# A change to a kernel

A Trainium2 kernel in raw Bass. Each change is traced through the code before it is run; then its result is given, and at the end why.

## The inputs

From the reference program:

~~~python
kernel_name = 'mk_adj_resnorm_d1_adj_r2_fb550d'
_drawn_inputs = setup_inputs
def setup_inputs(seed: int=0):
    np.random.seed(seed)
    _w = jnp.asarray
    def _rec_inputs():
        import jax
        import jax.numpy as jnp
        _gk = jax.random.key(seed)
        x = 7.22e-05 + 1 * jax.random.normal(jax.random.fold_in(_gk, 1), (2048, 512), jnp.float32)
        _w = (1.0 + jnp.arange(2048, dtype=jnp.float32)) ** (-0.5)
        _w = _w / _w.mean()
        _pij = jnp.clip(0.000976562 * _w[:, None] * _w[None, :], 0.0, 1.0)
        _a = jax.random.uniform(jax.random.fold_in(_gk, 2), (2048, 2048)) < _pij
        _a = jnp.logical_or(_a, jnp.swapaxes(_a, -1, -2))
        _a = jnp.logical_or(_a, jnp.eye(2048, dtype=bool))
        _af = _a.astype(jnp.float32)
        _d = jnp.maximum(_af.sum(-1), 1.0) ** (-0.5)
        _af = _af * _d[..., :, None] * _d[..., None, :]
        adj = _af
        return (x, adj)
    x, adj = _rec_inputs()
    def _L0_gnn_setup():
        import jax, jax.numpy as jnp
        import numpy as np
        N = 4096
        D = 512
        def adjacent_mat(adj):
            adj = adj + jnp.eye(adj.shape[0], dtype=adj.dtype)
            deg = jnp.sum(adj, axis=1)
            dinv = jnp.where(deg > 0, deg ** (-0.5), 0.0).astype(adj.dtype)
            return dinv[:, None] * adj * dinv[None, :]
        key = jax.random.key(seed)
        k1, k2 = jax.random.split(key)
        x = jax.random.normal(k1, (N, D), dtype=jnp.float32)
        Coefficient2 = 1e-08 * jnp.ones((N, N), dtype=jnp.float32)
        A = jax.random.uniform(k2, (N, N), dtype=jnp.float32)
        return {'x': x, 'Coefficient2': Coefficient2, 'A': A}
    _L0_gnn_all = _L0_gnn_setup()
    _L0_gnn_in = {k: v for k, v in _L0_gnn_all.items() if k in ()}
    del _L0_gnn_all
    return {'x': x, 'adj': adj}
def setup_inputs(seed=0):
    import zlib
    import numpy as np
    out = dict(_drawn_inputs(seed))
    spreads = {}
    factors = {}
    for name, (base, spread) in spreads.items():
        noise = np.random.default_rng([zlib.crc32(name.encode()), seed]).standard_normal(out[name].shape)
        drawn = base * np.exp(spread * noise) if base else spread * noise
        out[name] = jnp.asarray(drawn.astype(out[name].dtype))
    for name, factor in factors.items():
        out[name] = (out[name] * factor).astype(out[name].dtype)
    return out
~~~

## The kernel

This version passes the check below.

~~~python
def build(nc, x, adj, out):
    from contextlib import ExitStack
    import concourse.bass as bass
    from concourse import mybir
    F32, F32R, BF16 = mybir.dt.float32, mybir.dt.float32r, mybir.dt.bfloat16
    ALU = mybir.AluOpType
    ACT = mybir.ActivationFunctionType
    AX = mybir.AxisListType
    P = 128
    N, D = x.shape
    NB = N // P
    G = 4
    NR = NB - G
    CB = 4
    NC = NB // CB
    DEPTH = 4
    LOTS = 6
    FIRST_M, CS_AFTER, CS_MID = 1, 1, 3
    LEFT = [3, 3, 3, 3, 4, 4] + [5] * (NB - 6)
    FIRST_SUM, FIRST_HIGH, FIRST_LOW = {0: (0, 1), 1: (3,)}, {0: (0, 1), 1: (2, 3)}, {1: (1,), 2: (2, 3)}
    U_ORDER = [0, 1, 2, 3, 4, 5, 6, 7, 8, 9, 11, 12, 14, 15, 10, 13]
    U_HIGH = {(14, 0): 2, (14, 1): 2, (15, 0): 2}
    U_EARLY = 2
    U_VECTOR = (7, 9, 11)
    PANEL1_AFTER = 13
    LATE = 4
    EPS = 1e-5
    TINY = 1e-30
    F = 4
    S = 32
    NS = P // S
    NT = NB // NS
    SPAN = N // NS
    a_rows_strips = adj.rearrange("(m u q) (s c) -> m s q u c", u=NS, q=S, c=SPAN)
    a_cols_strips = adj.rearrange("(s t b) (m c) -> m s b t c", s=NS, b=S, c=P)
    a_rows = adj.rearrange("(b p) n -> b p n", p=P)
    a_cols = adj.rearrange("(k p) (m c) -> m p k c", p=P, c=P)
    x_rows = x.rearrange("(b p) d -> b p d", p=P)
    out_rows = out.rearrange("(b p) d -> b p d", p=P)
    ctx = ExitStack()
    with ctx:
        place = [16640]
        def at(name, shape, dt, offset):
            return nc.alloc_sbuf_tensor_at(name, shape, dt, offset=offset)
        def sb(name, shape, dt):
            size = F
            for n in shape[1:]:
                size *= n
            offset = place[0]
            place[0] += -(-size // 32) * 32
            return at(name, shape, dt, offset), offset
        def sem(name):
            return ctx.enter_context(nc.semaphore(name))
        u_hi, u_hi_at = sb("u_hi", [P, NB, D], F32R)
        u_lo, u_lo_at = sb("u_lo", [P, NB, D], F32R)
        u_raw = at("u_raw", [P, NB, D], F32, u_lo_at)
        UT = NB // 2
        un = at("un", [P, 2, D], F32, u_hi_at + UT * D * F)
        un_lo = at("un_lo", [P, 3, D], F32R, u_hi_at + (UT + 2) * D * F)
        un_hi = at("un_hi", [P, 3, D], F32R, u_hi_at + (UT + 5) * D * F)
        z, z_at = sb("z", [P, 2, NB, D], F32R)
        z_hi, z_lo = z[:, 0], z[:, 1]
        z_hi_at, z_lo_at = z_at, z_at + NB * D * F
        w0_hi = at("w0_hi", [P, LOTS, G, P], F32R, z_hi_at)
        w0_lo = at("w0_lo", [P, LOTS, G, P], F32R, z_lo_at)
        x_slots = [at(f"x_slots{h}", [P, 2, D], F32, where + LOTS * G * P * F) for h, where in
                   enumerate((z_hi_at, z_lo_at))]
        x_in = [x_slots[h][:, n] for h in range(2) for n in range(2)]
        rows_x = at("rows_x", [P, DEPTH - 2, NB, P], F32, z_hi_at + NB // 2 * D * F)
        cols_x = at("cols_x", [P, DEPTH - 2, NB, P], F32, z_lo_at + NB // 2 * D * F)
        w_hi, w_hi_at = sb("w_hi", [P, 2, NB, P], F32R)
        w_lo, w_lo_at = sb("w_lo", [P, 2, NB, P], F32R)
        at_first = at("at_first", [P, NB, P], F32, w_lo_at + NB * P * F)
        junk = at("junk", [P, 2, NB, P], BF16, w_hi_at + NB * P * F)
        rows, _ = sb("rows", [P, 2, NB, P], F32)
        cols, _ = sb("cols", [P, 2, NB, P], F32)
        row_strips = [rows[:, h].rearrange("p b c -> p (b c)").rearrange("p (u c) -> p u c", c=SPAN) for h in range(2)]
        col_acc, col_acc_at = sb("col_acc", [P, NB, P], F32)
        z_raw = at("z_raw", [P, 2, 2, D], F32R, col_acc_at)
        x_res = at("x_res", [P, 2, D], F32, col_acc_at)
        y_out = at("y_out", [P, 2, D], F32, col_acc_at + 2 * D * F)
        ident, _ = sb("ident", [P, P], F32)
        ident2, _ = sb("ident2", [P, P], F32)
        ones, _ = sb("ones", [P, 1], F32)
        mhalf, _ = sb("mhalf", [P, 1], F32)
        row_sum, _ = sb("row_sum", [P, 2, NB], F32)
        deg_part, _ = sb("deg_part", [P, NB], F32)
        deg, _ = sb("deg", [P, NB], F32)
        deg_pos, _ = sb("deg_pos", [P, NB], F32)
        deg_safe, _ = sb("deg_safe", [P, NB], F32)
        deg_pow, _ = sb("deg_pow", [P, NB], F32)
        dinv, _ = sb("dinv", [P, NB], F32)
        dinv_half, _ = sb("dinv_half", [P, NB], F32)
        stats, _ = sb("stats", [P, 2, 6], F32)
        mean_var, _ = sb("mean_var", [P, 2, 2], F32)
        var_eps, _ = sb("var_eps", [P, 2], F32)
        rstd, _ = sb("rstd", [P, 2], F32)
        ps = ctx.enter_context(nc.psum_tensor("ps", [P, 8, CB * P], F32))
        acc0 = [ps[:, m] for m in range(G)]
        tp = [ps[:, n].rearrange("p (b c) -> p b c", c=P) for n in (G, G + 1)]
        csum = ps[:, G + 2]
        acc = [ps[:, G + 3], ps[:, G + 2]]
        s_const = sem("constants_made")
        s_ident = sem("ident_made")
        s_rx = [sem(f"row_and_x_loaded{s}") for s in range(4)]
        s_c = [sem(f"col_part_loaded{s}") for s in range(4)]
        s_r0 = [sem(f"row0_half_loaded{h}") for h in range(2)]
        s_c0 = [sem(f"col0_half_loaded{h}") for h in range(2)]
        s_x0 = sem("x0_loaded")
        s_t0 = sem("g0_transposed")
        s_diag0 = sem("g0_diag_added")
        s_add0 = sem("g0_chunk_added")
        s_hi0 = sem("g0_hi_ready")
        s_lo0 = sem("g0_lo_ready")
        s_hiw = sem("g0_mirror_hi_ready")
        s_rsum = sem("row_summed")
        s_cnext = sem("col_acc_next_made")
        s_cmid = sem("col_acc_near_made")
        s_cacc = sem("col_acc_made")
        s_ones = sem("col_sum_in_psum")
        s_dpart = sem("deg_part_made")
        s_deg = sem("deg_made")
        s_safe = sem("deg_safe_made")
        s_pos = sem("deg_pos_made")
        s_pow = sem("deg_pow_made")
        s_dinv = sem("dinv_made")
        s_dhalf = sem("dinv_half_made")
        s_uh = sem("u_hi_ready")
        s_ul = sem("u_lo_ready")
        s_prod = sem("g0_step_done")
        s_used = sem("g0_u_used")
        s_row = [sem(f"row_loaded{s}") for s in range(2)]
        s_col = [sem(f"col_loaded{s}") for s in range(2)]
        s_row2 = [sem(f"row_loaded_again{s}") for s in range(2)]
        s_xres = [sem(f"xres_loaded{s}") for s in range(2)]
        s_out = [sem(f"out_stored{s}") for s in range(2)]
        s_un = sem("u_made")
        s_ustrip = [sem(f"u_in_strips{s}") for s in range(2)]
        s_uhs = sem("u_strips_hi_ready")
        s_uls = sem("u_strips_lo_ready")
        s_ulv = sem("u_strips_lo_ready_v")
        s_zstrip = [sem(f"z_in_strips{s}") for s in range(2)]
        s_at = sem("at_made")
        s_tr = sem("row0_transposed")
        s_evac = sem("row0_copied")
        s_diag = sem("diag_added")
        s_w = sem("w_summed")
        s_hi = sem("hi_ready")
        s_lo = sem("lo_ready")
        s_mm = sem("panel_done")
        s_zh = sem("z_hi_ready")
        s_zl = sem("z_lo_ready")
        s_zlast = sem("z_lo_of_last_ready")
        s_res = sem("residual_added")
        s_stat = sem("stats_made")
        s_var = sem("var_made")
        s_veps = sem("var_eps_made")
        s_rstd = sem("rstd_made")
        s_y = sem("y_normalised")
        block = ctx.enter_context(nc.Block())
        def piece(t, k, b0, b1):
            slot, shift = k % DEPTH, 0
            if k >= NB - DEPTH:
                slot, shift = 2 + k % 2, k - DEPTH * ((k - NB + DEPTH) // 2)
            of = ((rows, cols), (rows_x, cols_x))[slot // 2][t]
            return of[:, slot % 2, b0 - shift:b1 - shift, :]
        def chunks_of(k):
            return [(b, min(b + CB, NB)) for b in range(k, NB, CB)]
        def mirrored(k):
            return NR <= k < NB - 1
        def chunk_at(k):
            return sum(len(chunks_of(j)) + mirrored(j) for j in range(k))
        def chunk_end(k):
            return chunk_at(k) + len(chunks_of(k))
        def row_x_count(k):
            return 32 * (k // 4 + (k % 4 > 0))
        def col_count(k):
            return 16 * (k // 4 + (k % 4 > 0))
        def pieces_of(k):
            cs = chunks_of(k)
            if len(cs) == 1:
                return [(k, NB, chunk_end(k))]
            first = (len(cs) + 1) // 2
            return [(k, cs[first - 1][1], chunk_at(k) + first), (cs[first][0], NB, chunk_end(k))]
        def pieces_end(k):
            return sum(len(pieces_of(j)) for j in range(k + 1))
        HALF = NB // 2
        @block.sync
        def _(sp):
            def load_first():
                for h in range(2):
                    sp.dma_start(rows[:, 0, HALF * h:HALF * h + HALF].rearrange("p b c -> p (b c)"),
                                 a_rows[0, :, HALF * h * P:(HALF * h + HALF) * P]).then_inc(s_r0[h], 16)
                for h in range(2):
                    b = max(1, HALF * h)
                    sp.dma_start(piece(1, 0, b, HALF * h + HALF), a_cols[0, :, b:HALF * h + HALF]).then_inc(s_c0[h], 16)
                sp.dma_start(x_in[0], x_rows[0]).then_inc(s_x0, 16)
            def load_step(k):
                if k >= DEPTH:
                    sp.wait_ge(s_t0, chunk_end(k - DEPTH))
                if DEPTH <= k < NB - DEPTH:
                    sp.wait_ge(s_rsum, pieces_end(k - DEPTH))
                    sp.wait_ge(s_cacc, k - DEPTH + 1)
                    sp.wait_ge(s_lo0, k - DEPTH + 1)
                sp.dma_start(piece(0, k, k, NB).rearrange("p b c -> p (b c)"),
                             a_rows[k, :, k * P:N]).then_inc(s_rx[k % 4], 16)
                if k == DEPTH:
                    sp.wait_ge(s_lo, NC)
                if k < NB - 1:
                    sp.dma_start(piece(1, k, k + 1, NB), a_cols[k, :, k + 1:NB]).then_inc(s_c[k % 4], 16)
                if k >= 4:
                    sp.wait_ge(s_ul, k - 3)
                    sp.wait_ge(s_un, k - 3)
                sp.dma_start(x_in[k % 4], x_rows[k]).then_inc(s_rx[k % 4], 16)
            def place_of(k):
                return S * (k // NT), NS * (k % NT)
            def u_to_strips(k):
                part, tile = place_of(k)
                sp.wait_ge(s_un, k + 1)
                for a in range(NS):
                    sp.dma_start(u_raw[part:part + S, tile + a], un[S * a:S * a + S, k % 2]).then_inc(s_ustrip[k % 2], 16)
            def z_to_strips(n, m):
                part, tile = place_of(m)
                if m < NR:
                    sp.wait_ge(s_zl, m + 1)
                else:
                    sp.wait_ge(s_zlast, m - NR + 1)
                for a in range(NS):
                    sp.dma_start(z[part:part + S, :, tile + a].bitcast(F32), z_raw[S * a:S * a + S, n % 2].bitcast(F32)).then_inc(
                        s_zstrip[n % 2], 16)
            def load_row_strips(m, slot, signal):
                for s in range(NS):
                    sp.dma_start(row_strips[slot][S * s:S * s + S], a_rows_strips[m, s]).then_inc(signal, 16)
            def load_col_strips(p):
                for s in range(NS):
                    sp.dma_start(cols[S * s:S * s + S, p % 2], a_cols_strips[p, s]).then_inc(s_col[p % 2], 16)
            def slot_free(k):
                sp.wait_ge(s_t0, chunk_end(k))
                sp.wait_ge(s_rsum, pieces_end(k))
                sp.wait_ge(s_cacc, k + 1)
                sp.wait_ge(s_lo0, k + 1)
            load_first()
            for k in range(1, NB):
                if k >= LATE:
                    u_to_strips(k - LATE)
                load_step(k)
                if k == PANEL1_AFTER:
                    slot_free(NB - 2 * DEPTH)
                    load_row_strips(1, 0, s_row[0])
                    slot_free(NB - 2 * DEPTH + 1)
                    load_col_strips(1)
                elif k == PANEL1_AFTER + 1:
                    load_col_strips(2)
            for k in range(NB - LATE, NB):
                u_to_strips(k)
            sp.wait_ge(s_at, NC)
            load_row_strips(2, 0, s_row[0])
            made = [0, NR, NR + 1, 1, 2, NR + 2, NR + 3] + list(range(3, NR))
            def next_row(p):
                sp.wait_ge(s_at, NC * p)
                load_row_strips(p + 1, 0, s_row[0])
            def next_col(p):
                sp.wait_ge(s_lo, NC * p + NC)
                load_col_strips(p + 2)
            next_col(1)
            next_row(2)
            for n in range(3):
                z_to_strips(n, made[n])
            next_col(2)
            z_to_strips(3, made[3])
            next_row(3)
            z_to_strips(4, made[4])
            next_col(3)
            z_to_strips(5, made[5])
            next_row(4)
            z_to_strips(6, made[6])
            next_col(4)
            z_to_strips(7, made[7])
            for p in range(5, NR - 1):
                next_row(p)
                if p < NR - 2:
                    next_col(p)
                z_to_strips(p + G - 1, p - 1)
            sp.wait_ge(s_at, NC * (NR - 1))
            load_row_strips(0, 0, s_row2[0])
            sp.wait_ge(s_w, NC * NR)
            load_row_strips(1, 1, s_row2[1])
            z_to_strips(NB - 2, NR - 2)
            z_to_strips(NB - 1, NR - 1)
            sp.wait_ge(s_zstrip[0], 64 * (NB // 2))
            for j in range(2):
                sp.dma_start(x_res[:, j], x_rows[j]).then_inc(s_xres[j], 16)
            def next_panel(q, j):
                sp.wait_ge(s_at, NC * (NR + q))
                load_row_strips(q + 2, j, s_row2[j])
                sp.wait_ge(s_res, q + 1)
                sp.dma_start(x_res[:, j], x_rows[q + 2]).then_inc(s_xres[j], 16)
                store(q, j)
            def store(q, j):
                sp.wait_ge(s_y, q + 1)
                sp.dma_start(out_rows[q], y_out[:, j]).then_inc(s_out[j], 16)
            with sp.Fori(0, NB // 2 - 1) as i:
                for j in range(2):
                    next_panel(2 * i + j, j)
            for j in range(2):
                store(NB - 2 + j, j)
            for j in range(2):
                sp.wait_ge(s_out[j], 16 * (NB // 2))
        @block.gpsimd
        def _(pool):
            nc.gpsimd.memset(ones[:], 1.0).then_inc(s_const, 1)
            nc.gpsimd.memset(ident[:], 0.0).then_inc(s_const, 1)
            nc.gpsimd.memset(ident2[:], 0.0).then_inc(s_const, 1)
            nc.gpsimd.memset(mhalf[:], -0.5).then_inc(s_const, 1)
            nc.gpsimd.memset(col_acc[:], 0.0).then_inc(s_const, 1)
            pool.wait_ge(s_const, 5)
            for t, v in ((ident, 1.0), (ident2, 2.0)):
                nc.gpsimd.affine_select(out=t[:], in_=t[:], compare_op=ALU.not_equal, fill=v, base=0,
                                        pattern=[[-1, P]], channel_multiplier=1).then_inc(s_ident, 1)
            def invert_root(k):
                pool.wait_ge(s_safe, k + 1)
                nc.gpsimd.tensor_tensor(deg_pow[:, k:k + 1], deg_safe[:, k:k + 1], mhalf[:],
                                        ALU.pow).then_inc(s_pow, 1)
                pool.wait_ge(s_pow, k + 1)
                pool.wait_ge(s_pos, k + 1)
                nc.gpsimd.tensor_tensor(dinv[:, k:k + 1], deg_pow[:, k:k + 1], deg_pos[:, k:k + 1],
                                        ALU.mult).then_inc(s_dinv, 1)
            def accumulate(k, b0, b1, chunks, signal):
                pool.wait_ge(s_add0, chunks)
                return nc.gpsimd.tensor_tensor(col_acc[:, b0:b1], col_acc[:, b0:b1], piece(0, k, b0, b1),
                                               ALU.add).then_inc(signal, 1)
            def u_low_strips(n):
                t = U_ORDER[n]
                pool.wait_ge(s_uhs, n + 1)
                nc.gpsimd.tensor_tensor(u_lo[:, t], u_raw[:, t], u_hi[:, t], ALU.subtract).then_inc(s_uls, 1)
            def add_identity(p):
                s, tile = p // NT, NS * (p % NT)
                pool.wait_ge(s_col[p % 2], 64 * ((p + 1) // 2))
                for a in range(NS):
                    diag = cols[:, p % 2, tile + a, S * a:S * a + S]
                    last = nc.gpsimd.tensor_tensor(diag, diag, ident2[:, S * s:S * s + S], ALU.add)
                last.then_inc(s_diag, 1)
            for k in range(NB):
                n = chunk_at(k)
                b = k + 2
                if k < NB - 1:
                    if k >= 1:
                        pool.wait_ge(s_cacc, k)
                    accumulate(k, k + 1, b, n + 1, s_cnext)
                if len(chunks_of(k)) > 2:
                    b = k + 2 * CB
                    accumulate(k, k + 2, b, n + 2, s_cmid)
                invert_root(k)
                if b < NB:
                    accumulate(k, b, NB, chunk_end(k), s_cacc)
                if k == NR + 1:
                    add_identity(1)
                if k == NB - 2:
                    for n in range(U_EARLY):
                        u_low_strips(n)
            for n in range(U_EARLY, NB):
                if n not in U_VECTOR:
                    u_low_strips(n)
                if n == UT:
                    add_identity(2)
            for p in range(3, NR):
                add_identity(p)
            def rstd_of(q, j):
                pool.wait_ge(s_veps, q + 1)
                nc.gpsimd.tensor_tensor(rstd[:, j:j + 1], var_eps[:, j:j + 1], mhalf[:], ALU.pow).then_inc(s_rstd, 1)
            with pool.Fori(0, NB // 2) as i:
                for j in range(2):
                    rstd_of(2 * i + j, j)
        @block.tensor
        def _(pe):
            def passes(out_, hi, lo, mov_hi, mov_lo, first, last):
                nc.tensor.matmul(out_, hi, mov_hi, start=first, stop=False)
                nc.tensor.matmul(out_, hi, mov_lo, start=False, stop=False)
                return nc.tensor.matmul(out_, lo, mov_hi, start=False, stop=last)
            def transposes(bank, src, s):
                for b in range(src.shape[1]):
                    last = nc.tensor.transpose(tp[bank][:, b], src[:, b], ident[:])
                last.then_inc(s, 1)
            def transpose_chunk(k, n, b0, b1):
                if n < 2:
                    pe.wait_ge(s_evac, n + NC - 1)
                else:
                    pe.wait_ge(s_add0, n - 1)
                if k == 0:
                    pe.wait_ge(s_c0[(b1 - 1) // HALF], 16)
                elif b0 == k:
                    pe.wait_ge(s_rx[k % 4], row_x_count(k))
                    if k < NB - 1:
                        pe.wait_ge(s_c[k % 4], col_count(k))
                for b in range(b0, b1):
                    src = piece(0 if b == k else 1, k, b, b + 1)[:, 0]
                    last = nc.tensor.transpose(tp[n % 2][:, b - b0], src, ident[:])
                last.then_inc(s_t0, 1)
            def mirror_step(k):
                n = chunk_end(k)
                pe.wait_ge(s_add0, n)
                transposes(n % 2, piece(0, k, k + 1, NB), s_t0)
            def col_sums(k):
                pe.wait_ge(s_cnext, k)
                pe.wait_ge(s_deg, k)
                nc.tensor.matmul(csum[:, k:k + 1], col_acc[:, k], ones[:], start=True, stop=True).then_inc(s_ones, 1)
            def multiply0(k, m):
                if m == 0:
                    pe.wait_ge(s_ul, k + 1)
                    pe.wait_ge(s_lo0, k + 1)
                    if k > NR:
                        pe.wait_ge(s_add0, chunk_end(k - 1) + 1)
                if m < G:
                    last = passes(acc0[m], w0_hi[:, k % LOTS, m], w0_lo[:, k % LOTS, m], un_hi[:, k % 3], un_lo[:, k % 3],
                                  k == 0, k == NB - 1)
                    if m == G - 1:
                        last.then_inc(s_prod, 1)
                else:
                    pe.wait_ge(s_lo, k // CB + 1)
                    last = passes(acc[0], w_hi[:, 0, k], w_lo[:, 0, k], un_hi[:, k % 3], un_lo[:, k % 3],
                                  k == 0, k == NB - 1)
                    last.then_inc(s_mm if k == NB - 1 else s_used, 1)
            pe.wait_ge(s_ident, 2)
            for c in range(NC):
                pe.wait_ge(s_r0[CB * c // HALF], 16)
                if c >= 2:
                    pe.wait_ge(s_evac, c - 1)
                transposes(c % 2, rows[:, 0, CB * c:CB * c + CB], s_tr)
            left_over = []
            for k in range(NB):
                if k >= 1 and mirrored(k - 1):
                    mirror_step(k - 1)
                for n, (b0, b1) in enumerate(chunks_of(k)):
                    if n >= FIRST_M and left_over:
                        multiply0(*left_over.pop(0))
                    transpose_chunk(k, chunk_at(k) + n, b0, b1)
                    if 1 <= k < NR and n == min(CS_AFTER, len(chunks_of(k)) - 1):
                        col_sums(k)
                if k >= 1:
                    left_over += [(k - 1, m) for m in range(G + 1)]
                while len(left_over) > LEFT[k]:
                    if k >= NR and len(left_over) == LEFT[k] + CS_MID:
                        col_sums(k)
                    multiply0(*left_over.pop(0))
            for k, m in left_over:
                multiply0(k, m)
            for m in range(G + 1):
                multiply0(NB - 1, m)
            def multiply(g, j, mov_hi, mov_lo, tile_ready=lambda n: None, order=range(NB)):
                chunks = 0
                for n, t in enumerate(order):
                    if t // CB >= chunks:
                        chunks = t // CB + 1
                        pe.wait_ge(s_lo, NC * g + chunks)
                    tile_ready(n)
                    last = passes(acc[j], w_hi[:, j, t], w_lo[:, j, t], mov_hi[:, t], mov_lo[:, t],
                                  n == 0, n == NB - 1)
                last.then_inc(s_mm, 1)
            def u_ready(n):
                by_vector = sum(m <= n for m in U_VECTOR)
                if n in U_VECTOR:
                    pe.wait_ge(s_ulv, by_vector)
                else:
                    pe.wait_ge(s_uls, n + 1 - by_vector)
            multiply(1, 1, u_hi, u_lo, u_ready, U_ORDER)
            with pe.Fori(0, NR // 2 - 1) as i:
                for j in range(2):
                    p = 2 * i + 2 + j
                    pe.wait_ge(s_zl, p - 1)
                    multiply(p, j, u_hi, u_lo)
            def z_ready(t):
                if t % NS == 0:
                    n = NB - NT + t // NS
                    for m in (n, n - 1):
                        pe.wait_ge(s_zstrip[m % 2], 64 * (m // 2 + 1))
            pe.wait_ge(s_zl, NR - 1)
            multiply(NR, 0, z_hi, z_lo, z_ready)
            pe.wait_ge(s_zl, NR)
            multiply(NR + 1, 1, z_hi, z_lo)
            with pe.Fori(1, NB // 2) as i:
                for j in range(2):
                    q = 2 * i + j
                    pe.wait_ge(s_res, q - 1)
                    multiply(NR + q, j, z_hi, z_lo)
        @block.scalar
        def _(act):
            for c in range(NC):
                act.wait_ge(s_tr, c + 1)
                nc.scalar.activation(at_first[:, CB * c:CB * c + CB], tp[c % 2], ACT.Copy).then_inc(s_evac, 1)
            def high_first(c):
                act.wait_ge(s_w, c + 1)
                nc.scalar.activation(w_hi[:, 0, CB * c:CB * c + CB], cols[:, 0, CB * c:CB * c + CB],
                                     ACT.Copy).then_inc(s_hi, 1)
            u_tiles = iter(U_ORDER)
            def u_high_strips(count):
                for _ in range(count):
                    t = next(u_tiles)
                    k = NB - NT + t // NS
                    for n in (k, k - 1):
                        act.wait_ge(s_ustrip[n % 2], 64 * (n // 2 + 1))
                    if t >= UT:
                        act.wait_ge(s_ustrip[1], 64 * (NB // 2))
                        last = {11: 14, 14: 14, 12: 15, 15: 15, 10: NB, 13: NB}.get(t)
                        if last == NB:
                            act.wait_ge(s_prod, NB)
                            act.wait_ge(s_mm, 1)
                        elif last:
                            act.wait_ge(s_used, last)
                    nc.scalar.activation(u_hi[:, t], u_raw[:, t], ACT.Copy).then_inc(s_uhs, 1)
            def high1_chunk(p, j, c):
                act.wait_ge(s_w, NC * p + c + 1)
                nc.scalar.activation(w_hi[:, j, CB * c:CB * c + CB], cols[:, j, CB * c:CB * c + CB],
                                     ACT.Copy).then_inc(s_hi, 1)
            def high1(p, j):
                for c in range(NC):
                    high1_chunk(p, j, c)
            for k in range(NB):
                if k >= 1 and mirrored(k - 1):
                    j = k - 1
                    act.wait_ge(s_t0, chunk_end(j) + 1)
                    act.wait_ge(s_prod, NB - LOTS)
                    nc.scalar.activation(w0_hi[:, k % LOTS:k % LOTS + NB - k, j - NR], tp[chunk_end(j) % 2][:, 0:NB - k],
                                         ACT.Copy).then_inc(s_hiw, 1)
                if k >= 2:
                    act.wait_ge(s_rsum, pieces_end(k - 2))
                for t, (b0, b1, chunks) in enumerate(pieces_of(k)):
                    if k < NR:
                        act.wait_ge(s_add0, chunks)
                    else:
                        act.wait_ge(s_diag0, k - NR + 1)
                    nc.scalar.activation(junk[:, k % 2, b0:b1], piece(0, k, b0, b1), ACT.Copy,
                                         accum_out=row_sum[:, t, k:k + 1]).then_inc(s_rsum, 1)
                if k >= LOTS:
                    act.wait_ge(s_prod, k - LOTS + 1)
                b = max(k, NR)
                nc.scalar.activation(w0_hi[:, k % LOTS, b - NR:G], piece(0, k, b, NB), ACT.Copy).then_inc(s_hi0, 1)
                u_high_strips(U_HIGH.get((k, 0), 0))
                if k == NB - 1:
                    high1_chunk(1, 1, 0)
                if k == 0:
                    act.wait_ge(s_x0, 16)
                act.wait_ge(s_dinv, k + 1)
                if k >= 3:
                    act.wait_ge(s_used, k - 2)
                nc.scalar.activation(un_hi[:, k % 3], x_in[k % 4], ACT.Copy, scale=dinv[:, k:k + 1]).then_inc(s_uh, 1)
                if k >= 2:
                    act.wait_ge(s_ustrip[k % 2], 64 * (k // 2))
                nc.scalar.activation(un[:, k % 2], x_in[k % 4], ACT.Copy, scale=dinv[:, k:k + 1]).then_inc(s_un, 1)
                u_high_strips(U_HIGH.get((k, 1), 0))
                for c in FIRST_HIGH.get(k, ()):
                    high_first(c)
            def z_high(n, m, src, j):
                if not isinstance(n, int) or n >= 2:
                    act.wait_ge(s_zstrip[j], 64 * z_round(n))
                nc.scalar.activation(z_raw[:, j, 0], src, ACT.Copy, scale=dinv_half[:, bass.ds(m, 1)]).then_inc(s_zh, 1)
            def z_round(n):
                return n // 2
            u_high_strips(2)
            for c in range(1, NC):
                high1_chunk(1, 1, c)
            u_high_strips(NB - 8)
            act.wait_ge(s_prod, NB)
            act.wait_ge(s_mm, 1)
            act.wait_ge(s_dhalf, 1)
            z_high(0, 0, acc[0], 0)
            z_high(1, NR, acc0[0], 1)
            high1(2, 0)
            def z_after(p, i, j):
                act.wait_ge(s_mm, p + 1)
                act.wait_ge(s_zstrip[j], 64 * (i + G // 2))
                nc.scalar.activation(z_raw[:, j, 0], acc[j], ACT.Copy,
                                     scale=dinv_half[:, bass.ds(p, 1)]).then_inc(s_zh, 1)
            z_high(2, NR + 1, acc0[1], 0)
            act.wait_ge(s_mm, 2)
            z_high(3, 1, acc[1], 1)
            high1(3, 1)
            act.wait_ge(s_mm, 3)
            z_high(4, 2, acc[0], 0)
            z_high(5, NR + 2, acc0[2], 1)
            high1(4, 0)
            z_high(6, NR + 3, acc0[3], 0)
            z_after(3, 1, 1)
            with act.Fori(2, NR // 2 - 1) as i:
                for j in range(2):
                    p = 2 * i + j
                    act.wait_ge(s_mm, p)
                    high1(p + 1, 1 - j)
                    z_after(p, i, j)
            act.wait_ge(s_mm, NR - 2)
            high1(NR - 1, 1)
            z_after(NR - 2, NR // 2 - 1, 0)
            def high2(q, j):
                act.wait_ge(s_mm, NR + q - 1)
                for c in range(NC):
                    act.wait_ge(s_at, NC * (NR - 1 + q) + c + 1)
                    nc.scalar.activation(w_hi[:, j, CB * c:CB * c + CB], cols[:, j, CB * c:CB * c + CB],
                                         ACT.Copy).then_inc(s_hi, 1)
            high2(0, 0)
            z_after(NR - 1, NR // 2 - 1, 1)
            high2(1, 1)
            with act.Fori(1, NB // 2) as i:
                for j in range(2):
                    high2(2 * i + j, j)
        @block.vector
        def _(dve):
            dve.wait_ge(s_ident, 2)
            def add(out_, a, b, s):
                return nc.vector.tensor_tensor(out_, a, b, ALU.add).then_inc(s, 1)
            def degrees(k):
                two = len(pieces_of(k)) == 2
                made, signal = (deg_part, s_dpart) if two else (deg, s_deg)
                dve.wait_ge(s_rsum, pieces_end(k) - two)
                if k == 0:
                    nc.vector.tensor_scalar(made[:, 0:1], row_sum[:, 0, 0:1], 0.5, None, ALU.mult).then_inc(signal, 1)
                else:
                    dve.wait_ge(s_ones, k)
                    nc.vector.tensor_scalar(made[:, k:k + 1], csum[:, k:k + 1], row_sum[:, 0, k:k + 1], 0.5, ALU.add,
                                            ALU.mult).then_inc(signal, 1)
                if two:
                    dve.wait_ge(s_rsum, pieces_end(k))
                    dve.wait_ge(s_dpart, k + 1)
                    nc.vector.tensor_scalar(deg[:, k:k + 1], row_sum[:, 1, k:k + 1], 0.5, deg_part[:, k:k + 1],
                                            ALU.mult, ALU.add).then_inc(s_deg, 1)
                dve.wait_ge(s_deg, k + 1)
                one = 1.0 if k < NR else 0.0
                nc.vector.tensor_scalar(deg_safe[:, k:k + 1], deg[:, k:k + 1], one, TINY, ALU.add,
                                        ALU.max).then_inc(s_safe, 1)
                nc.vector.tensor_scalar(deg_pos[:, k:k + 1], deg[:, k:k + 1], -one, None, ALU.is_gt).then_inc(s_pos, 1)
            def u_low(k):
                dve.wait_ge(s_uh, k + 1)
                nc.vector.scalar_tensor_tensor(un_lo[:, k % 3], x_in[k % 4], dinv[:, k:k + 1], un_hi[:, k % 3], ALU.mult,
                                               ALU.subtract).then_inc(s_ul, 1)
            def low(g, j, c, src):
                dve.wait_ge(s_hi, NC * g + c + 1)
                nc.vector.tensor_tensor(w_lo[:, j, CB * c:CB * c + CB], src, w_hi[:, j, CB * c:CB * c + CB],
                                        ALU.subtract).then_inc(s_lo, 1)
            def transpose_chunk(c, source, target):
                nc.vector.transpose(target[:, CB * c:CB * c + CB].rearrange("p t (u q) -> p u t q", q=S),
                                    source[:, :, P * c:P * c + P].rearrange("p u (t q) -> p u t q", q=S)
                                    ).then_inc(s_at, 1)
            def panel1(p, j):
                def sum_chunk(c):
                    dve.wait_ge(s_at, NC * (p - 1) + c + 1)
                    add(cols[:, j, CB * c:CB * c + CB], rows[:, 1, CB * c:CB * c + CB],
                        cols[:, j, CB * c:CB * c + CB], s_w)
                def low_chunk(c):
                    low(p, j, c, cols[:, j, CB * c:CB * c + CB])
                dve.wait_ge(s_row[0], 64 * p)
                dve.wait_ge(s_w, NC * p)
                transpose_chunk(0, row_strips[0], rows[:, 1])
                transpose_chunk(1, row_strips[0], rows[:, 1])
                yield
                dve.wait_ge(s_diag, p + 1)
                sum_chunk(0)
                transpose_chunk(2, row_strips[0], rows[:, 1])
                sum_chunk(1)
                yield
                transpose_chunk(3, row_strips[0], rows[:, 1])
                sum_chunk(2)
                low_chunk(0)
                sum_chunk(3)
                yield
                for c in range(1, NC):
                    low_chunk(c)
            def whole(pieces):
                for _ in pieces:
                    pass
            def sum_first(c):
                b = CB * c
                if c == 0:
                    dve.wait_ge(s_add0, 1)
                    add(cols[:, 0, 0], rows[:, 0, 0], ident2[:], s_diag)
                    b = 1
                dve.wait_ge(s_evac, c + 1)
                add(cols[:, 0, b:CB * c + CB], at_first[:, b:CB * c + CB], cols[:, 0, b:CB * c + CB], s_w)
            first_pieces = panel1(1, 1)
            for k in range(NB):
                if k >= 1 and mirrored(k - 1):
                    dve.wait_ge(s_hiw, k - NR)
                    nc.vector.tensor_tensor(w0_lo[:, k % LOTS:k % LOTS + NB - k, k - 1 - NR], tp[chunk_end(k - 1) % 2][:, 0:NB - k],
                                            w0_hi[:, k % LOTS:k % LOTS + NB - k, k - 1 - NR], ALU.subtract).then_inc(s_add0, 1)
                if k == 1:
                    dve.wait_ge(s_x0, 16)
                    u_low(0)
                    low(0, 0, 0, cols[:, 0, 0:CB])
                if k >= 1:
                    dve.wait_ge(s_rx[k % 4], row_x_count(k))
                n = chunk_at(k)
                for t, (b0, b1) in enumerate(chunks_of(k)):
                    dve.wait_ge(s_t0, n + 1)
                    w = piece(0, k, b0, b1)
                    add(w, tp[n % 2][:, 0:b1 - b0], w, s_add0)
                    n += 1
                    if k >= 2 and t == min(1, len(chunks_of(k)) - 1):
                        u_low(k - 1)
                if k >= NR:
                    diag = piece(0, k, k, k + 1)[:, 0]
                    dve.wait_ge(s_add0, n)
                    add(diag, diag, ident2[:], s_diag0)
                for c in FIRST_LOW.get(k, ()):
                    low(0, 0, c, cols[:, 0, CB * c:CB * c + CB])
                for c in FIRST_SUM.get(k, ()):
                    sum_first(c)
                degrees(k)
                if k == 0:
                    sum_first(2)
                b = max(k, NR)
                dve.wait_ge(s_hi0, k + 1)
                nc.vector.tensor_tensor(w0_lo[:, k % LOTS, b - NR:G], piece(0, k, b, NB),
                                        w0_hi[:, k % LOTS, b - NR:G], ALU.subtract).then_inc(s_lo0, 1)
                if k > NR:
                    if k == NR + 1:
                        dve.wait_ge(s_col[1], 64)
                    next(first_pieces)
            u_low(NB - 1)
            dve.wait_ge(s_dinv, NB)
            nc.vector.tensor_scalar(dinv_half[:], dinv[:], 0.5, None, ALU.mult).then_inc(s_dhalf, 1)
            def z_low(n, m, src, j, signal=s_zl):
                dve.wait_ge(s_zh, n + 1)
                nc.vector.scalar_tensor_tensor(z_raw[:, j, 1], src, dinv_half[:, bass.ds(m, 1)], z_raw[:, j, 0],
                                               ALU.mult, ALU.subtract).then_inc(signal, 1)
            whole(first_pieces)
            for n in U_VECTOR:
                t = U_ORDER[n]
                dve.wait_ge(s_uhs, n + 1)
                nc.vector.tensor_tensor(u_lo[:, t], u_raw[:, t], u_hi[:, t], ALU.subtract).then_inc(s_ulv, 1)
            second = panel1(2, 0)
            next(second)
            next(second)
            z_low(0, 0, acc[0], 0)
            z_low(1, NR, acc0[0], 1, s_zlast)
            whole(second)
            z_low(2, NR + 1, acc0[1], 0, s_zlast)
            third = panel1(3, 1)
            next(third)
            next(third)
            z_low(3, 1, acc[1], 1)
            whole(third)
            z_low(4, 2, acc[0], 0)
            fourth = panel1(4, 0)
            next(fourth)
            next(fourth)
            z_low(5, NR + 2, acc0[2], 1, s_zlast)
            whole(fourth)
            z_low(6, NR + 3, acc0[3], 0, s_zlast)
            z_low(G + 3, 3, acc[1], 1)
            with dve.Fori(2, NR // 2 - 1) as i:
                for j in range(2):
                    p = 2 * i + j
                    whole(panel1(p + 1, 1 - j))
                    z_low(G + p, p, acc[j], j)
            whole(panel1(NR - 1, 1))
            z_low(NB - 2, NR - 2, acc[0], 0)
            def panel2(q, i, j):
                def low_chunk(c):
                    low(NR + q, j, c, cols[:, j, CB * c:CB * c + CB])
                dve.wait_ge(s_row2[j], 64 * i + 64)
                dve.wait_ge(s_lo, NC * (NR + q - 1))
                transpose_chunk(0, row_strips[j], cols[:, j])
                for c in range(1, NC):
                    transpose_chunk(c, row_strips[j], cols[:, j])
                    low_chunk(c - 1)
                low_chunk(NC - 1)
            def finish(q, i, j, again):
                dve.wait_ge(s_xres[j], 16 * i + 16)
                if again:
                    dve.wait_ge(s_out[j], 16 * i)
                dve.wait_ge(s_mm, NR + q + 1)
                add(y_out[:, j], acc[j], x_res[:, j], s_res)
                dve.wait_ge(s_res, q + 1)
                nc.vector.bn_stats(stats[:, j], y_out[:, j]).then_inc(s_stat, 1)
                dve.wait_ge(s_ident, 2)
                dve.wait_ge(s_stat, q + 1)
                nc.vector.bn_aggr(mean_var[:, j], stats[:, j]).then_inc(s_var, 1)
                dve.wait_ge(s_var, q + 1)
                nc.vector.tensor_scalar(var_eps[:, j:j + 1], mean_var[:, j, 1:2], EPS, None, ALU.add).then_inc(s_veps, 1)
                dve.wait_ge(s_rstd, q + 1)
                nc.vector.tensor_scalar(y_out[:, j], y_out[:, j], mean_var[:, j, 0:1], rstd[:, j:j + 1],
                                        ALU.subtract, ALU.mult).then_inc(s_y, 1)
            panel2(0, 0, 0)
            z_low(NB - 1, NR - 1, acc[1], 1)
            panel2(1, 0, 1)
            finish(0, 0, 0, False)
            panel2(2, 1, 0)
            finish(1, 0, 1, False)
            with dve.Fori(1, NB // 2 - 1) as i:
                for j in range(2):
                    q = 2 * i + j
                    panel2(q + 1, i + j, 1 - j)
                    finish(q, i, j, True)
            panel2(NB - 1, NB // 2 - 1, 1)
            finish(NB - 2, NB // 2 - 1, 0, True)
            finish(NB - 1, NB // 2 - 1, 1, True)
def kernel(x, adj):
    import numpy as np
    import concourse.bacc as bacc
    from concourse import mybir
    from concourse.bass_utils import run_bass_kernel_spmd
    nc = bacc.Bacc("TRN2", target_bir_lowering=False, num_devices=1)
    arrays = {"x": np.ascontiguousarray(x), "adj": np.ascontiguousarray(adj)}
    aps = [nc.dram_tensor(n, a.shape, mybir.dt.float32, kind="ExternalInput").ap() for n, a in arrays.items()]
    out = nc.dram_tensor("out", arrays["x"].shape, mybir.dt.float32, kind="ExternalOutput").ap()
    build(nc, *aps, out)
    return run_bass_kernel_spmd(nc, [arrays], core_ids=[0]).results[0]["out"]
~~~

## The check

Each version is built for the chip and then run in the instruction-level simulator with its race detector on. The run must end, and the outputs must be finite and agree with the reference within bounds. A version can fail by a data race, a semaphore race, a deadlock, NaN or inf, wrong values, a read of memory that it has not written, or a refusal by the build. The simulator fills memory that was never written with NaN and refuses most reads of bytes that still belong to an earlier tile. The race detector takes semaphore waits and drains, with what follows from them, as order. Queue order serves between TensorE's matmuls and transposes, except in the row-tile case below; on another engine it does not order a compute instruction's write after an earlier compute instruction's read, whatever the distance. It also counts as data races, when nothing orders them, two engines on one PSUM bank and 32-partition quadrant, reads included; two matmuls from different row tiles of one tiling mode into one bank and quadrant; and two Pool instructions in which different Q7 cores both read or both write the same 16 partitions, the cores being counted from each operand's start partition. A wait on an engine's compute instruction covers its earlier compute instructions. Most reads of SBUF or PSUM bytes last written under another tensor's name are refused, padding included.

## Change 1, to the kernel above

~~~diff
--- before.py
+++ after.py
@@ -19,7 +19,7 @@
     LEFT = [3, 3, 3, 3, 4, 4] + [5] * (NB - 6)
     FIRST_SUM, FIRST_HIGH, FIRST_LOW = {0: (0, 1), 1: (3,)}, {0: (0, 1), 1: (2, 3)}, {1: (1,), 2: (2, 3)}
     U_ORDER = [0, 1, 2, 3, 4, 5, 6, 7, 8, 9, 11, 12, 14, 15, 10, 13]
-    U_HIGH = {(14, 0): 2, (14, 1): 2, (15, 0): 2}
+    U_HIGH = {(14, 0): 2, (15, 1): 4}
     U_EARLY = 2
     U_VECTOR = (7, 9, 11)
     PANEL1_AFTER = 13
@@ -558,7 +558,7 @@
             u_high_strips(2)
             for c in range(1, NC):
                 high1_chunk(1, 1, c)
-            u_high_strips(NB - 8)
+            u_high_strips(NB - 2 - sum(U_HIGH.values()))
             act.wait_ge(s_prod, NB)
             act.wait_ge(s_mm, 1)
             act.wait_ge(s_dhalf, 1)
@@ -638,7 +638,7 @@
                 nc.vector.transpose(target[:, CB * c:CB * c + CB].rearrange("p t (u q) -> p u t q", q=S),
                                     source[:, :, P * c:P * c + P].rearrange("p u (t q) -> p u t q", q=S)
                                     ).then_inc(s_at, 1)
-            def panel1(p, j):
+            def panel1(p, j, behind=False):
                 def sum_chunk(c):
                     dve.wait_ge(s_at, NC * (p - 1) + c + 1)
                     add(cols[:, j, CB * c:CB * c + CB], rows[:, 1, CB * c:CB * c + CB],
@@ -655,9 +655,12 @@
                 transpose_chunk(2, row_strips[0], rows[:, 1])
                 sum_chunk(1)
                 yield
+                if not behind:
+                    low_chunk(0)
                 transpose_chunk(3, row_strips[0], rows[:, 1])
                 sum_chunk(2)
-                low_chunk(0)
+                if behind:
+                    low_chunk(0)
                 sum_chunk(3)
                 yield
                 for c in range(1, NC):
@@ -673,7 +676,7 @@
                     b = 1
                 dve.wait_ge(s_evac, c + 1)
                 add(cols[:, 0, b:CB * c + CB], at_first[:, b:CB * c + CB], cols[:, 0, b:CB * c + CB], s_w)
-            first_pieces = panel1(1, 1)
+            first_pieces = panel1(1, 1, True)
             for k in range(NB):
                 if k >= 1 and mirrored(k - 1):
                     dve.wait_ge(s_hiw, k - NR)
~~~

### Trace

**Step 1. The hunks.**
- Hunk 1: `U_HIGH` becomes `{(14, 0): 2, (15, 1): 4}`. On ScalarE the casts `u_raw` → `u_hi` of tiles 2 to 5 move later. Semaphores: `s_ustrip` (waits) and `s_uhs` (increments).
- Hunk 2: `u_high_strips(NB - 8)` becomes `NB - 2 - sum(U_HIGH.values())`.
- Hunk 3: `panel1` gains `behind=False`.
- Hunk 4: `low_chunk(0)` moves ahead of `transpose_chunk(3, ...)` and `sum_chunk(2)` unless `behind`. Buffers: `w_lo`, `cols`, `rows[:, 1]`. Semaphores: `s_hi`, `s_lo`, `s_at`, `s_w`.
- Hunk 5: `first_pieces = panel1(1, 1, True)`.

**Step 2. Tile counts (hunks 1, 2).** The sum is 6, so the last call takes 16 - 2 - 6 = 8 tiles, as 16 - 8 did. The new ScalarE sequence is: tiles 0 and 1 at (14,0); 2, 3, 4, 5 at (15,1); 6 and 7 right after the loop; eight more after `high1_chunk(1, 1, 1..3)`. The iterator gives 16 tiles in all, and the nth `s_uhs` increment still means `U_ORDER[n-1]`.

**Step 3. Could the later `s_ustrip` waits be met by the wrong increments?** Tiles 2 and 3 give k = 12 and wait for `s_ustrip[0]` ≥ 448 and `s_ustrip[1]` ≥ 384. At (15,1) `un` 14 has been written, so the DMAs of strip 14 may already be raising `s_ustrip[0]` past 448. But before writing `un` 14 ScalarE ran `act.wait_ge(s_ustrip[k % 2], 64 * (k // 2))`, which is 448. So 448 was seen before strip 14 could be issued, since `u_to_strips(14)` waits for `s_un` ≥ 15.

Tiles 4 and 5 give k = 13 and wait for `s_ustrip[1]` ≥ 448 and `s_ustrip[0]` ≥ 448. ScalarE waits for that same 448 before `un` 15, and strip 15 needs `s_un` ≥ 16. The data of strips 12 and 13 have landed in full: each wait covers whole sets of four DMAs at 16, which matches the Trainium skill's DMA page, where only the full count shows that the data landed.

**Step 4. Does someone need tiles 2 to 5 before (15,1)?** GpSimd at k = 14 runs `u_low_strips` for n = 0 and 1, needing `s_uhs` ≥ 1 and 2; both come from (14,0), before ScalarE's wait on `s_dinv` ≥ 15. GpSimd then does `invert_root(15)`, and only after its k loop asks for `s_uhs` ≥ 3. ScalarE reaches (15,1) after `s_dinv` ≥ 16, which `invert_root(15)` gives. VectorE's first `s_uhs` wait is 8, after its loop. TensorE's `u_ready` comes after all of `multiply0`. SP issues `u_to_strips(12)` and `(13)` on `s_un` ≥ 13 and 14, made earlier in ScalarE's order. There is no cycle.

**Step 5. Memory of the moved casts.** They write `u_hi` tiles 2 to 5, below `UT` = 8, where no `un`, `un_lo` or `un_hi` lies. They read `u_raw`, written under that name by the strip DMAs. The overwrite of those bytes as `u_lo` waits for `s_uhs` n + 1 on GpSimd. Strips 14 and 15 still in flight go to tiles 8 to 15. No overlap.

**Step 6. Panel 1 (hunk 5).** With `behind` true the third section is transpose 3, sum 2, low 0, sum 3, the old order. At k = 15 low 0 waits for `s_hi` ≥ 5. `high1_chunk(1, 1, 0)` gives it on `s_w` ≥ 5, raised by `sum_chunk(0)` at k = 14. That cast sits before ScalarE's `s_dinv` ≥ 16 wait. The number of yields is unchanged, so the `next` calls still line up.

**Step 7. Panels 2 to 4: can the early low 0 block transpose 3 for ever?** Transpose 3 completes `s_at` NC·p, which `next_row(p)` on SP waits for, and later `z_to_strips` queue behind it.
- Panel 2: low 0 needs `s_hi` ≥ 9. ScalarE runs `z_high(0)`, `z_high(1)` with no strip wait, then `high1(2, 0)` chunk 0 on `s_w` ≥ 9, raised in section two. SP's `next_row(2)` at `s_at` ≥ 8 comes later.
- Panel 3: low 0 needs `s_hi` ≥ 13. Ahead of it are `z_high(2)` on strip 0, `s_mm` ≥ 2, and `z_high(3)` on strip 1. SP sends strips 0 to 2 after `next_row(2)`, which needs only panel 2, and well before `next_row(3)`. `z_low(3)` waits for the fourth `s_zh`, given by that `z_high(3)`.
- Panel 4: low 0 needs `s_hi` ≥ 17, after `s_mm` ≥ 3, `z_high(4)` (strip 2) and `z_high(5)` (strip 3). `z_to_strips(3)` needs `s_zl` ≥ 2 from `z_low(3)`, issued before `whole(third)`; it precedes `next_row(3)`.

None of these paths passes through the panel's own transpose 3.

**Step 8. The loop and the last panel.** At p = 5: panel 6, low 0 needs `s_hi` ≥ 25. ScalarE must finish `z_after(4, 2, 0)` (`s_mm` ≥ 5, `s_zstrip[0]` ≥ 256, strip 6) and see `s_mm` ≥ 5. Strip 6 follows `next_row(4)` at `s_at` ≥ 16, so panel 4 suffices. `s_mm` 5 is panel 4's product, needing `s_zl` ≥ 3. First trip p = 4: `s_mm` ≥ 4 is panel 3's product, and `z_after(3, 1, 1)` needs strip 5, sent before `next_row(4)`. Last, panel 11: `s_mm` ≥ 10, the product of panel 9, whose data were made two panels back. All flow forward.

**Step 9. Is `w_lo[:, j, 0:4]` overwritten while TensorE still reads it?** The old reader is panel p - 2. `low` waits for `s_hi` NC·p + 1, and ScalarE raised that only after `s_mm` ≥ p - 1: 1 for panel 2, 2 for panel 3, 3 for panel 4, p in the loop for panel p + 1. The same wait orders the reads of `w_hi` and, through ScalarE's `s_w` wait, of `cols` after `sum_chunk(0)`. The VectorE page's warning that DRAIN does not make a same-engine read-after-write safe is thus met by a semaphore chain.

**Step 10. Neighbours of the move.** Transpose 3 writes `rows[:, 1, 12:16]`; its last reader, the previous panel's sum 3, is covered by `dve.wait_ge(s_w, NC * p)`. Sums 2 and 3 keep their own `s_at` waits. `s_lo` still rises in order 0, 1, 2, 3, so TensorE's `NC * g + chunks` keeps its meaning, and `next_col` still waits for all four. The operands are the same, starting at partition 0 on both inputs.

**Step 11. Weighing.** Nothing found fails. The riskiest new access is the early write of `w_lo` chunk 0 in panels 2 to 11. It is closed by `dve.wait_ge(s_hi, NC * g + c + 1)` behind ScalarE's `s_mm` wait. The strip waits at (15,1) are closed by the `s_ustrip` wait before `un`. The forecast is a pass, with the same arithmetic in a different order of issue.

Verdict before the run: it passes the check (chance of passing: 94 in 100).

### Result

The version passed the check.

## Why change 1 passed

A near version deadlocked:

~~~text
DeadlockException: Deadlock detected!
simulate(): machine quiescent with 35 timeline(s) still parked — deadlock:
  core 0 I-1500: parked on SemWait { wait: SyncWait { sync_type: semaphore, id: 151, ant_name: Some("u_strips_lo_ready"), wait_mode: sem_ge_imm, wait_value: Some(11), wait_reg: None }, receive_overhead_ns: 29 }
  core 0 I-2177: parked on SemWait { wait: SyncWait { sync_type: semaphore, id: 162, ant_name: Some("panel_done"), wait_mode: sem_ge_imm, wait_value: Some(2), wait_reg: None }, receive_overhead_ns: 4 }
[cut]
~~~

From that version to this one:

~~~diff
--- before.py
+++ after.py
@@ -20,5 +20,5 @@
     FIRST_SUM, FIRST_HIGH, FIRST_LOW = {0: (0, 1), 1: (3,)}, {0: (0, 1), 1: (2, 3)}, {1: (1,), 2: (2, 3)}
     U_ORDER = [0, 1, 2, 3, 4, 5, 6, 7, 8, 9, 11, 12, 14, 15, 10, 13]
-    U_HIGH = {(14, 0): 1, (15, 0): 2}
+    U_HIGH = {(14, 0): 2, (15, 1): 4}
     U_EARLY = 2
     U_VECTOR = (7, 9, 11)
@@ -559,5 +559,5 @@
             for c in range(1, NC):
                 high1_chunk(1, 1, c)
-            u_high_strips(NB - 8)
+            u_high_strips(NB - 2 - sum(U_HIGH.values()))
             act.wait_ge(s_prod, NB)
             act.wait_ge(s_mm, 1)
~~~

Most at risk is the number of ScalarE casts: `s_uhs` must reach 16. `u_low_strips(n)` on GpSimd waits `s_uhs` ≥ n + 1, and TensorE's `u_ready` then waits on `s_uls`. Here `U_HIGH` gives 2 + 4 = 6, the bare call 2, and `u_high_strips(NB - 2 - sum(U_HIGH.values()))` 8: 16 in all.

The near version's map gives 1 + 2 = 3, yet it kept `NB - 8` = 8, so 3 + 2 + 8 = 13 casts. GpSimd stops at n = 13, which needs 14. Skipping n = 7, 9 and 11 it has made 10 increments of `s_uls`, and TensorE asks for 13 + 1 - 3 = 11: the parked wait on `u_strips_lo_ready` for 11. Panel 1 never ends, so `panel_done` stays at 1; the wait for 2 is likely ScalarE's `act.wait_ge(s_mm, 2)`. The first kernel paired `NB - 8` with a map summing to 6.

The moved `low_chunk(0)` is safe because its `s_hi` wait depends only on that panel's first sum, earlier panels' products and strips already sent, never on the `transpose_chunk(3, ...)` now behind it. The rule, that each wait value needs increments that add up to it, from work that does not itself wait behind it, comes from the code and the message.

On a chip. No chip run of this version is shown, and a pass in the simulator leaves that open.

The trace in hindsight. The forecast was right. Step 2 decided it, counting 2, 4, 2 and 8 casts to 16; Steps 4, 7 and 8 showed that the later casts and the earlier `low_chunk(0)` wait on nothing behind themselves. The run settles, for the simulator only, the doubts over strip waits at (15,1) and over `w_lo` reuse. No step rested on left-out lines. The shortfall in casts that stopped the near version is absent here.

To carry over. When a table spreads a fixed number of producer steps over several places and a literal covers the rest, add up all the places and compare the total with the largest value that any consumer waits for.
